# A change to a kernel

A Trainium2 kernel in raw Bass. Each change is traced through the code before it is run; then its result is given, and at the end why.

## The inputs

From the reference program:

~~~python
kernel_name = 'mk_gnn_preln_d2_gnn_r16_4a58ac'
~~~

The reference program's inputs, by name, type and shape:

~~~text
x: float32 [5000, 64]
src: int32 [165000]
dst: int32 [165000]
edge_attr_64: float32 [165000, 64]
edge_weight: float32 [165000]
L0_gnn_encW: float32 [64, 64]
L0_gnn_encb: float32 [64]
L0_gnn_eencW: float32 [64, 64]
L0_gnn_eencb: float32 [64]
L0_gnn_convW1: float32 [4, 64, 128]
L0_gnn_convb1: float32 [4, 128]
L0_gnn_convLnG: float32 [4, 128]
L0_gnn_convLnB: float32 [4, 128]
L0_gnn_convW2: float32 [4, 128, 64]
L0_gnn_convb2: float32 [4, 64]
L0_gnn_t: float32 [4]
L0_gnn_normG: float32 [4, 64]
L0_gnn_normB: float32 [4, 64]
L0_gnn_linW: float32 [64, 64]
L0_gnn_linb: float32 [64]
~~~

## The kernel

This version passes the check below. Parts that the changes do not touch are left out, as marked.

~~~python
from contextlib import ExitStack
import concourse.bass as bass
from concourse import mybir
F32 = mybir.dt.float32
BF16 = mybir.dt.bfloat16
I32 = mybir.dt.int32
ALU = mybir.AluOpType
ACT = mybir.ActivationFunctionType
AX_X = mybir.AxisListType.X
P = 128
N, D, E, L = 5000, 64, 165000, 4
D2 = 2 * D
NT = N // 125
NPAD = P * NT
K = 12
W = P * K
NW = 54
HALF = NW * W
LAST = 4
LW = NW - LAST // 2 + LAST
FULLW = LW - LAST
EPAD = 2 * HALF
GT = 4
NG = K // GT
# ... lines 25 to 35 left out
NC_CHUNK = 5
CT = NT // NC_CHUNK
MC = 10
MT = NT // MC
# ... lines 40 to 43 left out
ROWS = EPAD // W
ROWS_REAL = E // W
assert B_PARTS * K == B_REAL and NPAD == 5120 and CPART * CTILE == FLAT and ZCOLS * P * NW * L == EPAD * D
class Chain:
    def __init__(self, eng, sem, base=0):
        self.eng, self.sem, self.base, self.n = eng, sem, base, 0
    def __call__(self, ins):
        self.n += 1
        ins.then_inc(self.sem, 1)
        self.eng.wait_ge(self.sem, self.base + self.n)
def gnn(nc, x, src, dst, edge_attr, edge_weight, encW, encb, eencW, eencb, W1, b1, lnG, lnB, W2, b2,
# ... lines 55 to 58 left out
    src_tile, wgt_tile, lo_tile, hi_tile = (dram(f"{n}_tile", [EPAD]) for n in ("src", "wgt", "lo", "hi"))
# ... lines 60 to 62 left out
    h_tab = dram("h_tab", [NPAD, D])
# ... lines 64 to 67 left out
    with ExitStack() as whole:
        def sb(name, shape, dt=F32, ctx=whole):
            return ctx.enter_context(nc.sbuf_tensor(name, shape, dt))[tuple([slice(None)] * len(shape))]
        def sem(name):
            return whole.enter_context(nc.semaphore(name))
# ... lines 73 to 76 left out
        last_idx = sb("last_idx", [P, NT], I32)
        first_idx = sb("first_idx", [P, NT], I32)
        win_hot = sb("win_hot", [P, LW])
        patch_i = sb("patch_i", [P, 3], I32)
        cpen = sb("cpen", [1, 1])
        x_acc = sb("x_acc", [P, NT, D])
        xin = sb("xin", [P, NT, D])
        h_cur = sb("h_cur", [P, NT, D])
        W1s = sb("W1s", [D + 1, L, D2])
        W2s = sb("W2s", [D2, L, D])
        lnGs = sb("lnGs", [D2, L])
        lnBs = sb("lnBs", [D2, L])
        ln_eps = sb("ln_eps", [P, 1])
        b2s = sb("b2s", [P, L, D])
        nGs = sb("nGs", [P, L, D])
        nBs = sb("nBs", [P, L, D])
        ts = sb("ts", [P, L])
# ... lines 94 to 99 stand in the diff
        turn = whole.enter_context(nc.psum_tensor("turn", [P, 1024], F32))[:, :]
        ps = [bank[:, i * 512:(i + 1) * 512] for bank, count in ((zl, 3), (rx, 3), (turn, 2)) for i in range(count)]
        with ExitStack() as c:
            dflat_i = sb("dflat_i", [P, FLAT], I32, c)
# ... lines 104 to 108 left out
            row_i = sb("node_row_i", [P, P + 1], I32, c)
            row_t_i = sb("node_col_i", [P, NT], I32, c)
# ... lines 111 to 125 left out
            before = sb("before", [P, NT], F32, c)
# ... lines 127 to 143 left out
            cleared, pool_made, id_made = sem("cleared"), sem("pool_made"), sem("id_made")
            in_dst, in_par, in_x, in_enc, in_bfirst, in_cpen = (
                sem(f"in_{n}") for n in ("dst", "par", "x", "enc", "bfirst", "cpen"))
            out_tabs, out_dst, out_pen, out_h = (
                sem(f"out_{n}") for n in ("tabs", "dst", "pen", "h"))
            dst_f, pen_f, bcnt_ok, bcnt_ps, tiles_ok, cnt_ok = (
                sem(f"has_{n}") for n in ("dstf", "penf", "bcnt", "bcntps", "tiles", "cnt"))
            hots_ok, tiles_ps, end1_ok, prev_ps, before_ps = (
                sem(f"has_{n}") for n in ("hots", "tilesps", "end1", "prevps", "beforeps"))
            xnT_ps, xnT_sb, enc_ps, enc_sb = (
                sem(f"has_{n}") for n in ("xnTps", "xnTsb", "encps", "encsb"))
            g_cleared, norm_v, norm_a, norm_g = (sem(n) for n in ("g_cleared", "norm_v", "norm_a", "norm_g"))
            RG = 5
            in_rows = [sem(f"in_rows{i}") for i in range(RG)]
            set_step = sem("set_step")
            N_CLEAR = 7
            with nc.Block() as block:
# ... lines 161 to 171 stand in the diff
                    sp.wait_ge(pen_f, 1)
                    sp.dma_start(run_pen[0:EPAD].rearrange("(p i) -> p i", i=FLAT), pen[:, :]).then_inc(out_pen, 16)
                    sp.dma_start(run_pen[EPAD:EPAD + 16].unsqueeze(0), pen_end[:, :]).then_inc(out_pen, 16)
                    sp.wait_ge(out_pen, 32)
                    sp.dma_start(cpen_b[:, :], run_pen[HALF:HALF + 1].unsqueeze(0)).then_inc(in_cpen, 16)
                    for k in range(NC_CHUNK):
                        sp.wait_ge(enc_sb, k + 1)
                        sp.dma_start(h_tab.rearrange("(p t) d -> p t d", t=NT)[:, k * CT:(k + 1) * CT, :],
                                     h_cur[:, k * CT:(k + 1) * CT, :]).then_inc(out_h, 16)
                    sp.wait_ge(cleared, N_CLEAR)
                    sp.wait_ge(g_cleared, 1)
                    sp.dma_start(sums[ZROW:ZROW + P, 0:D], ones[:, 0:D]).then_inc(out_tabs, 16)
# ... lines 184 to 189 stand in the diff
                    g.dma_start(b_first_i[:, :], dst[HALF:HALF + 1].partition_broadcast(P)).then_inc(in_bfirst, 16)
                    g.iota(row_i[:, :], [[NT, P + 1]], 0, 0).then_inc(pool_made, 1)
                    g.iota(row_t_i[:, :], [[1, NT]], -NT, 0).then_inc(pool_made, 1)
                    g.iota(node_i[:, :], [[1, NT]], 0, NT).then_inc(pool_made, 1)
                    g.iota(win_i[:, 0:FULLW], [[W, FULLW]], HALF, 0).then_inc(pool_made, 1)
                    g.iota(win_i[:, FULLW:LW + 1], [[W // 2, LAST + 1]], HALF + FULLW * W, 0).then_inc(pool_made, 1)
# ... lines 196 to 208 left out
                                    ALU.mult).then_inc(norm_g, 1)
                    g.wait_ge(tiles_ok, 1)
                    g.wait_ge(out_dst, 32)
# ... lines 212 to 217 stand in the diff
                    for p0, p1 in ((0, 112), (112, N // NT)):
                        a.dma_start(h_cur[p0:p1, :, :].rearrange("p t d -> p (t d)"),
# ... lines 220 to 224 left out
                    a.dma_start(attrW[D:D2, D:D2], eencW).then_inc(in_par, 16)
                    with nc.allow_non_contiguous_dma("columns of parameters, once"):
                        a.dma_start(attrB[0:D, :], eencb.unsqueeze(1)).then_inc(in_par, 16)
                        a.dma_start(attrB[D:D2, :], eencb.unsqueeze(1)).then_inc(in_par, 16)
# ... lines 229 to 235 left out
                    for dest, v in ((nGs, normG), (nBs, normB)):
                        a.dma_start(dest[:, 0:L - 1, :].rearrange("p l d -> p (l d)"),
                                    v[1:L, :].rearrange("l d -> (l d)").partition_broadcast(P)).then_inc(in_par, 16)
                        a.dma_start(dest[:, L - 1, :], v[0, :].partition_broadcast(P)).then_inc(in_par, 16)
# ... lines 240 to 254 left out
                def _(pe):
# ... lines 256 to 295 left out
                def _(v):
# ... lines 297 to 360 left out
                    v.wait_ge(enc_sb, NC_CHUNK)
# ... lines 362 to 370 left out
                    link(v.tensor_tensor(win_hot[:, :], win_le[:, 0:LW], win_le[:, 1:LW + 1], ALU.subtract))
# ... lines 372 to 387 left out
                    link(v.tensor_copy(first_idx[:, :], before[:, :]))
                    link(v.scalar_tensor_tensor(out=cnt_t[:, :], in0=cnt_r[:, :], scalar=-1.0 - ZROW, in1=has[:, :],
# ... lines 390 to 404 stand in the diff
            u = [sb(f"u{i}", [P, W], F32, c) for i in range(2)]
            segmax = sb("segmax", [P, W], F32, c)
# ... lines 407 to 409 left out
            st_all = sb("st_all", [P, 2, 2, K, D2], F32, c)
# ... lines 411 to 413 left out
            wmax = sb("wmax", [P, LW], F32, c)
            wjunk = sb("wjunk", [P, LW], F32, c)
            wmean = sb("wmean", [P, 3, L], F32, c)
            tcur = sb("tcur", [P, 2], F32, c)
            ncur = sb("ncur", [P, 2, D], F32, c)
            lncur = sb("lncur", [D2, 2], F32, c)
            W1c = sb("W1c", [D + 1, D2], F32, c)
            W2c = sb("W2c", [D2, D], F32, c)
            prow = sb("prow", [1, 4, D2], F32, c)
# ... lines 423 to 426 left out
            ptmp = sb("ptmp", [1, 2, D], F32, c)
            pagg = sb("pagg", [1, 2, D], F32, c)
# ... lines 429 to 453 stand in the diff
                sem(n) for n in ("z_ps", "u_ok", "l_ok", "diff_ok", "ex_ok", "max_ok", "sums_ok", "back_ps", "back_sb"))
            dve_step, node_step, centre_step, den_ok, tcur_ok, gather_go = (
                sem(n) for n in ("dve_step", "node_step", "centre_step", "den_ok", "tcur_ok", "gather_go"))
            carry_ok, prow_ps, pold_in, pdiff_ok, pexp_ok, pnew_ok, patched = (
                sem(n) for n in ("carry_ok", "prow_ps", "pold_in", "pdiff_ok", "pexp_ok", "pnew_ok", "patched"))
            hin_ok, hinT_ps, hinT_sb, y_ps, ysum_ok, yroot_ok, y_ok, yT_ps, zT_sb, o_ps = (
                sem(n) for n in ("hin_ok", "hinT_ps", "hinT_sb", "y_ps", "ysum_ok", "yroot_ok", "y_ok", "yT_ps", "zT_sb",
                                 "o_ps"))
            x_ok, xsum_ok, xroot_ok, ha_ok, h_ok, tab_out = (
                sem(n) for n in ("x_ok", "xsum_ok", "xroot_ok", "ha_ok", "h_ok", "tab_out"))
            at_ps, at_sb, heads_zero, load_go = sem("at_ps"), sem("at_sb"), sem("heads_zero"), sem("load_go")
            BU = 2 * NG
            idx_last_in, feat_out = sem("idx_last_in"), [sem(f"feat_out{i}") for i in range(2)]
            FT0 = 16
            LAST_LISTS = sum(E - h * HALF - FULLW * W - s * W // 2 > 0 for s in range(LAST) for h in range(2))
            Z0, U0, L0, M0, S0, BP0, BS0, A0, D0 = DEPTH * NG, NG, 2, 2, 2, 2 * BU, BU + 1, 2, 1
            PAIRS = LW // 2
            FULL_PAIRS = FULLW // 2
            XG_LAYER = 32 * GT * FULLW // DEPTH + 32 * GT // 2 * LAST // DEPTH
# ... lines 473 to 483 left out
            with nc.Block() as block:
                @block.sync
                def _(sp):
# ... lines 487 to 494 left out
                    def load_penalties(g, w, b):
                        sp.wait_ge(max_ok, g + 1)
                        sp.wait_ge(l_ok, g + 1)
                        sp.sem_inc(load_go, 1)
# ... lines 499 to 510 left out
                    def load_small(g, s, b, first):
                        sp.wait_ge(z_ps, NG * g + NG - NG * 2 + Z0)
                        at_ = FULLW * W + s * W // 2
                        if first:
                            for h in range(2):
                                kept = min(max(E - h * HALF - at_, 0), W // 2)
                                n, begin = (kept // (K // 2), h * HALF + at_) if kept else (P, 0)
                                piece = slice(begin, begin + n * K // 2)
                                sp.dma_start(ea[b][0:n, h, 0:K // 2, :], edge_attr[piece, :].rearrange("(p k) f -> p k f", k=K // 2)
                                             ).then_inc(ea_in[b], 16)
                        else:
                            sp.dma_start(turned[b][:, :, 0:GC // 2], feat_v[FULLW + s, :, :, 0:GC // 2]).then_inc(ea_in[b], 16)
                        sp.wait_ge(max_ok, g + 1)
                        sp.wait_ge(l_ok, g + 1)
                        sp.sem_inc(load_go, 1)
                        for h in range(2):
# ... lines 527 to 537 stand in the diff
                            for h in range(2):
                                n = min(max(E - h * HALF - at_, 0), W // 2) // (K // 2)
                                if n:
                                    sp.dma_start(idx_last[0:n, s, h, :], src[h * HALF + at_:h * HALF + at_ + n * K // 2]
                                                 .rearrange("(p k) -> p k", k=K // 2)).then_inc(idx_last_in, 16)
                    halves = sums[0:EPAD, :].rearrange("(h x) c -> h x c", h=2)
                    def store_small(g, s, b):
                        sp.wait_ge(back_sb, BU * (g + 1) + BS0)
                        begin = FULLW * W + s * W // 2
                        sp.dma_start(halves[:, begin:begin + W // 2, :].rearrange("h (p k) c -> p h (k c)", k=K // 2),
                                     st[b][:, :, 0:K // 2, :].rearrange("p h k c -> p h (k c)")).then_inc(st_out[b], 16)
# ... lines 549 to 552 left out
                    head_pieces = run_head[0:EPAD, :].rearrange("(g p i) d -> g p (i d)", g=L * NW, p=P)
                    def clear(g):
                        sp.dma_start(head_pieces[g], zeros[:, :]).then_inc(heads_zero, 16)
                    def store_nodes(k):
# ... lines 557 to 578 stand in the diff
                                load(l * LW + 2 * i + 2 + b, 2 * i + 2 + b, b, first)
                                if first:
                                    keep_features(2 * i + b, b)
                                store(l * LW + 2 * i + b, 2 * i + b, b)
                                clear(l * NW + 2 * i + b)
                        for b in range(2):
                            load_small(l * LW + FULLW + b, b, b, first)
                            if first:
                                keep_features(FULLW - 2 + b, b)
                            store(l * LW + FULLW - 2 + b, FULLW - 2 + b, b)
                            clear(l * NW + FULLW - 2 + b)
                        for b in range(2):
                            load_small(l * LW + FULLW + 2 + b, 2 + b, b, first)
                            if first:
                                keep_features(FULLW + b, b, GT // 2)
                            store_small(l * LW + FULLW + b, b, b)
                            clear(l * NW + FULLW + b)
                        for b in range(2):
                            if first:
                                keep_features(FULLW + 2 + b, b, GT // 2)
                            store_small(l * LW + FULLW + 2 + b, 2 + b, b)
                        for b in range(2):
                            sp.wait_ge(st_out[b], 16 * PAIRS * (l + 1) + 32)
                        sp.dma_start(pold.rearrange("p a d -> p (a d)"), sums[bass.ds(last, 1), :]).then_inc(pold_in, 16)
                        sp.dma_start(hrow[:, :], h_tab[bass.ds(split, 1), :]).then_inc(pold_in, 16)
                        sp.wait_ge(pnew_ok, l + 1)
                        sp.dma_start(h_tab[bass.ds(split, 1), :], hnew[:, :]).then_inc(patched, 16)
                        sp.wait_ge(patched, 32 * l + 16)
                        sp.dma_start(h_cur[:, bass.ds(split_t, 1), :], h_tab.rearrange("(p t) d -> p t d", t=NT)
                                     [:, bass.ds(split_t, 1), :]).then_inc(patched, 16)
                        for b in range(2):
                            sp.wait_ge(feat_out[b], 16 * PAIRS + FT0)
                            load((l + 1) * LW + b, b, b, False)
                        for k in range(MC):
                            sp.wait_ge(h_ok, MC * l + k + 1)
                            store_nodes(k)
                    layer(0, True)
                    with sp.Fori(1, L) as l:
                        layer(l, False)
                    sp.wait_ge(tab_out, 16 * MC * L + 16)
                    sp.wait_ge(out_lists, 16 * 5)
                    sp.wait_ge(out_tabs, 16 * (2 + ACCS))
                    sp.wait_ge(heads_zero, 16 * L * NW)
                    for b in range(2):
                        sp.wait_ge(ea_in[b], 32 * PAIRS + 16 * (PAIRS * (L - 1) + 1))
                        sp.wait_ge(rp_in[b], rp_count(L, 0, GT))
                @block.gpsimd
                def _(g_):
                    def window(g, w, l, b, gt=GT, small=None):
                        if small is None:
                            g_.wait_ge(idx_ok, l * FULLW + w + 1)
                            g_.sem_inc(gather_go, 1)
                        for k in range(NG * gt):
                            if k % gt == 0:
                                g_.wait_ge(z_ps, NG * g + k // gt + 1 - NG * DEPTH + Z0)
                                g_.sem_inc(gather_go, 1)
                            for h in range(2):
# ... lines 636 to 648 stand in the diff
                            g_.wait_ge(st_out[b], 16 * PAIRS * (l + 1) + 32)
                            g_.sem_inc(gather_go, 1)
# ... lines 651 to 656 stand in the diff
                    pe.sem_inc(back_ps, BP0)
                    def forward(g, i, l, b, turn_, place, gt=GT):
                        pe.wait_ge(ea_in[b], ea_count(l, i))
                        first = isinstance(l, int)
                        for gr in range(NG if first else 0):
                            pe.wait_ge(at_sb, NG * g + gr + 1 - 2 + A0)
                            if gr == 0:
                                pe.wait_ge(back_sb, BU * (g - 1) + BS0)
                            for j in range(gt):
                                for h in range(2):
                                    ins = pe.matmul(ps[6 + (b + gr) % 2][h * D:(h + 1) * D, j * P:(j + 1) * P],
                                                    ea[b][:, h, gr * gt + j, :], ident[:, :], start=True, stop=True)
                            ins.then_inc(at_ps, 1)
                        pe.wait_ge(diff_ok, g + D0)
                        for gr in range(NG):
                            if first:
                                pe.wait_ge(at_sb, NG * g + gr + 1 + A0)
                            pe.matmul(ps[gr][:, 0:gt * P], attrW[:, :], (at if first else turned)[b][:, gr, 0:gt * P],
                                      start=True, stop=True)
                            pe.wait_ge(xg_in[place][gr], xg_count(l, turn_, gt, NG * place + gr))
# ... lines 677 to 681 left out
                    def back(g, b, gt=GT):
                        for r in range(BU):
                            gr, s_ = r % NG, r // NG
# ... lines 685 to 694 left out
                    def layer(l):
# ... lines 696 to 709 left out
                        pe.wait_ge(back_sb, BU * (g0 + LW) + BS0)
# ... lines 711 to 714 left out
                        pe.wait_ge(u_ok, NG * (g0 + LW) + U0)
                        pe.wait_ge(patched, 32 * (l + 1))
                        base = MC * l
                        for k in range(MC + 1):
# ... lines 719 to 730 left out
                            if k < MC:
# ... lines 732 to 736 left out
                            if k:
# ... lines 738 to 740 left out
                                for j in range(MT):
                                    ins = pe.matmul(ps[2][:, j * D:(j + 1) * D], zT[:, j * P:(j + 1) * P], W2c[:, :],
                                                    start=True, stop=True)
                                ins.then_inc(o_ps, 1)
                    layer(0)
                    with pe.Fori(1, L) as l:
# ... lines 747 to 753 stand in the diff
                            a.dma_start(dest[r0:r1, :], lst[r0 * W:r1 * W].rearrange("(r i) -> r i", i=W)).then_inc(in_lists, 16)
                        a.dma_start(dest[ROWS_REAL:ROWS, 0:E - whole_rows], lst[whole_rows:E].unsqueeze(0)).then_inc(in_lists, 16)
                    a.sem_inc(u_ok, U0)
                    for b in range(2):
                        a.sem_inc(feat_out[b], FT0)
                    a.sem_inc(at_sb, A0)
                    a.sem_inc(l_ok, L0)
                    a.sem_inc(back_sb, BS0)
                    for b in range(2):
                        a.sem_inc(st_out[b], 32)
                    def logits(g, i, l, b, gt=GT):
                        width = NG * gt * P
                        for gr in range(NG if isinstance(l, int) else 0):
                            a.wait_ge(z_ps, NG * (g - 1) + gr + 1 + Z0)
                            a.wait_ge(at_ps, NG * g + gr + 1)
                            if gr == 0:
                                a.wait_ge(feat_out[b], 16 * i + FT0)
                            a.activation(at[b][:, gr, 0:gt * P], ps[6 + (b + gr) % 2][:, 0:gt * P], ACT.Copy).then_inc(at_sb, 1)
# ... lines 772 to 774 left out
                        for gr in range(NG):
                            a.wait_ge(z_ps, NG * g + gr + 1 + Z0)
# ... lines 777 to 782 left out
                    def empty(g, i, l, b, gt=GT):
                        a.wait_ge(st_out[b], 16 * (l * PAIRS + i) + 32)
                        for r in range(BU):
                            gr, s_ = r % NG, r // NG
# ... lines 787 to 795 left out
                    def layer(l):
# ... lines 797 to 854 left out
                def _(v):
                    lists = idx_full.rearrange("p w h k -> p (w h k)")
                    v.wait_ge(idx_full_in, 32)
                    for b in range(DEPTH):
                        v.tensor_copy(idx[b].rearrange("p h k -> p (h k)"), lists[:, b * 2 * K:(b + 1) * 2 * K]).then_inc(idx_ok, 1)
                    v.sem_inc(max_ok, M0)
                    v.sem_inc(ha_ok, 1)
                    v.sem_inc(sums_ok, S0)
                    v.sem_inc(diff_ok, D0)
                    STEPS = 6
                    def next_lists(w, b):
                        v.tensor_copy(idx[b].rearrange("p h k -> p (h k)"), lists[:, bass.ds(w * 2 * K, 2 * K)]).then_inc(idx_ok, 1)
                    def window(g, w, i, l, b, place, width=W):
                        link = Chain(v, dve_step, g * STEPS)
                        v.wait_ge(l_ok, g + 1 + L0)
                        if width == W:
                            next_lists(w + DEPTH, place)
                        link(v.tensor_tensor_scan(rx[:, 0:width], rp[b][:, 0:width], zl[:, 0:width], carry[:, 0:1], ALU.min, ALU.max))
                        v.tensor_tensor_scan(segmax[:, 0:width][:, ::-1], rp[b][:, 1:width + 1][:, ::-1], rx[:, 0:width][:, ::-1], -BIG,
                                             ALU.min, ALU.max).then_inc(max_ok, 1)
                        v.wait_ge(max_ok, g + 1 + M0)
                        v.tensor_scalar(step[:, :], segmax[:, 0:1], carry[:, 0:1], 0.0, ALU.subtract, ALU.max)
                        v.tensor_copy(wmax[:, w:w + 1] if isinstance(w, int) else wmax[:, bass.ds(w, 1)], segmax[:, 0:1])
                        v.tensor_tensor(rx[:, 0:width], segmax[:, 0:width], zl[:, 0:width], ALU.subtract).then_inc(diff_ok, 1)
                        v.wait_ge(diff_ok, g + 1 + D0)
                        link(v.tensor_copy(carry[:, 0:1], segmax[:, width - 1:width]))
# ... lines 881 to 886 stand in the diff
                                                    op0=ALU.add, op1=ALU.mult))
                        v.tensor_tensor_scan(num[b][:, 0:width], keep[b][:, 0:width], rx[:, 0:width], start2[:, 1:2],
                                             ALU.mult, ALU.add).then_inc(sums_ok, 1)
                        v.wait_ge(sums_ok, g + 1 + S0)
                        link(v.tensor_copy(carry[:, 1:2], den[b][:, width - 1:width]))
# ... lines 892 to 897 stand in the diff
                    for n, (mat, parts, width) in enumerate(((W1s, D + 1, D2), (W2s, D2, D), (b2s, P, D))):
                        mean = wmean[0:parts, n, :]
                        link(v.tensor_reduce(mean, mat[:, :, :], AX_X, ALU.add))
                        link(v.tensor_scalar(mean, mean, 1.0 / width, None, ALU.mult))
                        link(v.tensor_tensor(mat[:, :, :], mat[:, :, :], mean.unsqueeze(2).broadcast_to([parts, L, width]),
                                             ALU.subtract))
                    v.memset(hinT[D:D + 1, :], 1.0)
                    def by_edge(t):
                        return t.rearrange("r (p j) -> r p j", j=K)
                    def by_tile(t):
                        return t.rearrange("r (j p) -> r p j", j=K)
# ... lines 909 to 911 left out
                    link(v.tensor_copy(by_edge(src_t), by_tile(src_i)))
                    v.tensor_copy(by_edge(off_t), by_tile(wgt_n))
                    link(v.tensor_scalar(lo_t[:, :], src_t[:, :], 1.0 / NT, 0.5 / NT - 0.5, ALU.mult, ALU.add))
# ... lines 915 to 917 left out
                    link(v.scalar_tensor_tensor(out=hi_t[:, :], in0=lo_t[:, :], scalar=-float(NT), in1=src_t[:, :],
# ... lines 919 to 926 left out
                        else:
                            ins.then_inc(lists_ok, 1)
# ... lines 929 to 936 stand in the diff
                    v.wait_ge(lin_ok, 1)
                    v.wait_ge(idx_full_in, 16 * 6)
                    with v.Fori(0, L) as l:
# ... lines 940 to 942 left out
                        v.tensor_copy(W1c[:, :], W1s[:, bass.ds(l, 1), :].rearrange("k l m -> k (l m)"))
                        v.tensor_copy(W2c[:, :], W2s[:, bass.ds(l, 1), :].rearrange("k l m -> k (l m)"))
                        v.wait_ge(ha_ok, MC * l + 1)
                        v.tensor_copy(ncur[:, 0:1, :], nGs[:, bass.ds(l, 1), :])
                        v.tensor_copy(ncur[:, 1:2, :], nBs[:, bass.ds(l, 1), :])
                        v.tensor_copy(lncur[:, 0:1], lnGs[:, bass.ds(l, 1)])
                        v.tensor_copy(lncur[:, 1:2], lnBs[:, bass.ds(l, 1)])
                        v.tensor_tensor(x_acc[:, :, :], x_acc[:, :, :], b2s[:, bass.ds(l, 1), :].broadcast_to([P, NT, D]),
                                        ALU.add)
                        link(v.tensor_copy(tcur[:, 0:1], ts[:, bass.ds(l, 1)]))
                        v.tensor_scalar(tcur[:, 1:2], tcur[:, 0:1], EPS, None, ALU.mult).then_inc(tcur_ok, 1)
                        with v.Fori(0, FULLW // DEPTH) as i:
                            for n in range(DEPTH):
                                window(l * LW + DEPTH * i + n, DEPTH * i + n, DEPTH // 2 * i + n // 2, l, n % 2, n)
                        for s in range(LAST):
                            window(l * LW + FULLW + s, FULLW + s, FULL_PAIRS + s // 2, l, s % 2, None, W // 2)
                        v.wait_ge(dve_step, (l + 1) * LW * STEPS)
# ... lines 960 to 964 left out
                        link(v.tensor_tensor(pmax[:, :], prow[:, 0, 0:D], prow[:, 3, D:D2], ALU.max))
                        v.tensor_tensor(pdiff[:, 0, :], pmax[:, :], prow[:, 0, 0:D], ALU.subtract)
                        v.tensor_tensor(pdiff[:, 1, :], pmax[:, :], prow[:, 3, D:D2], ALU.subtract).then_inc(pdiff_ok, 1)
# ... lines 968 to 973 left out
                        link(v.reciprocal(pagg[:, :, :], pair[:, :, 0, :]))
                        link(v.tensor_tensor(pagg[:, :, :], pair[:, :, 1, :], pagg[:, :, :], ALU.mult))
                        link(v.tensor_tensor(pagg[:, 0, :], pagg[:, 0, :], pagg[:, 1, :], ALU.subtract))
                        v.tensor_tensor(hnew[:, :], hrow[:, :], pagg[:, 0, :], ALU.add).then_inc(pnew_ok, 1)
                        base = MC * l
                        for k in range(MC + 3):
                            if k < MC:
                                cs = slice(k * MT, (k + 1) * MT)
                                v.wait_ge(dn_in[k], dn_count(l))
                                if k > 1:
                                    v.wait_ge(hinT_ps, base + k - 1)
                                agg = hin[:, k % 2, :, :]
                                link(v.reciprocal(agg, dn[:, cs, 0:D]))
                                v.tensor_tensor(agg, dn[:, cs, D:D2], agg, ALU.mult).then_inc(hin_ok, 1)
                            if 1 < k < MC + 2:
# ... lines 989 to 992 left out
                            if 0 < k <= MC:
# ... lines 994 to 997 left out
                                v.tensor_tensor(y[:, :, :], ps[6 + (k - 1) % 2].rearrange("p (t d) -> p t d", d=D2),
                                                yinv.unsqueeze(2).broadcast_to([P, MT, D2]), ALU.mult).then_inc(y_ok, 1)
# ... lines 1000 to 1012 left out
        with ExitStack() as c:
# ... lines 1014 to 1047 left out
            fclr, ftri, ftrash, fT_ps, fT_sb, fo_ps, fo_ok, f_step, fh_ok, h2_out = (
                sem(f"f_{n}") for n in ("clr", "tri", "trash", "Tps", "Tsb", "ops", "ook", "step", "hok", "h2out"))
            fc_ok, fsum_ok, froot_ok = (sem(f"f_{n}") for n in ("centred", "sum", "root"))
            hd_in, ls_in, run_in = ([sem(f"{n}{i}") for i in range(2)] for n in ("hd_in", "ls_in", "run_in"))
            added = [sem(f"added{i}") for i in range(ACCS)]
            heads_out, hdT_ps, kept_ok, scan_ok, gh_ps, gh_sb = (
                sem(n) for n in ("heads_out", "hdT_ps", "kept_ok", "scan_ok", "gh_ps", "gh_sb"))
            eq_ok, merged_ps, v_sb, tgt_ok, m_step, scat_go, landed = (
                sem(n) for n in ("eq_ok", "merged_ps", "v_sb", "tgt_ok", "m_step", "scat_go", "landed"))
            z_ok, zsum_ps = sem("z_ok"), sem("zsum_ps")
            tab_in, tab_sum, out_ok = [sem("tab_in0"), sem("tab_in1")], sem("tab_sum"), sem("out_ok")
# ... lines 1059 to 1068 left out
            with nc.Block() as block:
                @block.sync
                def _(sp):
# ... lines 1072 to 1077 left out
                    def load_lists(w, b):
                        sp.wait_ge(scan_ok, NG * w - NG + SC0)
                        for h in range(2):
                            sp.dma_start(rp[b][h * D:(h + 1) * D, :], run_pen[bass.ds(h * HALF + w * W, W)]
                                         .partition_broadcast(D)).then_inc(run_in[b], 16)
                        sp.wait_ge(tgt_ok, w + 1)
                        sp.sem_inc(load_go, 1)
                        for h in range(2):
                            piece = bass.ds(h * HALF + w * W, W)
                            for dest, lst in ((sf, src_tile), (wl, wgt_tile), (lol, lo_tile), (hil, hi_tile)):
                                sp.dma_start(dest[b][:, h, :], lst[piece].rearrange("(p k) -> p k", k=K)).then_inc(ls_in[b], 16)
                            sp.dma_start(srcB[b][:, h, :], src_flat[bass.ds(h * HALF + w * W, W)]
                                         .partition_broadcast(P)).then_inc(ls_in[b], 16)
                    for b in range(2):
                        load_lists(b, b)
                    sp.wait_ge(fh_ok, MC)
# ... lines 1094 to 1113 left out
                    sp.dma_start(out.rearrange("(p t) d -> p (t d)", t=NT),
                                 xin[0:N // NT, :, :].rearrange("p t d -> p (t d)")).then_inc(out_ok, 16)
                    sp.wait_ge(out_ok, 16)
                @block.gpsimd
                def _(g_):
                    g_.sem_inc(landed, 1)
                    g_.iota(trash_i[:, :], [[1, 1]], TRASH, 1).then_inc(ftrash, 1)
                    g_.iota(row_i[:, :], [[1, P]], 0, 0).then_inc(ftrash, 1)
                    g_.wait_ge(fclr, 1)
                    g_.affine_select(out=tri[:, :], in_=tri[:, :], compare_op=ALU.is_gt, fill=0.0, base=0,
                                     pattern=[[-1, P]], channel_multiplier=1).then_inc(ftri, 1)
                    for t_ in range(NT):
                        if t_ % MT == 0:
                            g_.wait_ge(fh_ok, t_ // MT + 1)
                        g_.indirect_dma_start(run_head[:, :], bass.IndirectOffsetOnAxis(
                            ap=first_idx[:, t_:t_ + 1], axis=0), h_cur[:, t_, :], None).then_inc(heads_out, 16)
                    def scatter(w, b, first=False):
                        g_.wait_ge(tgt_ok, w + 1 + T0)
                        g_.sem_inc(scat_go, 1)
                        for t_ in range(ST):
                            if t_ % TB == 0:
                                g_.wait_ge(v_sb, NB * w + t_ // TB + 1 + V0)
                                g_.sem_inc(scat_go, 1)
                            i, r = t_ % ACCS, t_ // ACCS
                            if not first or r:
                                g_.wait_ge(added[i], 16 * (WRITES[i] * w + r))
                                g_.sem_inc(landed if t_ == ACCS - 1 else scat_go, 1)
                            elif t_ == ACCS - 1:
                                g_.sem_inc(landed, 1)
# ... lines 1143 to 1151 left out
                def _(pe):
                    pe.sem_inc(merged_ps, MP0)
                    pe.sem_inc(hdT_ps, HP0)
                    pe.sem_inc(gh_ps, GP0)
                    pe.sem_inc(zsum_ps, ZS0)
# ... lines 1157 to 1170 left out
                    pe.wait_ge(fo_ok, MC)
# ... lines 1172 to 1211 left out
                    def window(w, b, nxt, second):
                        for n in range(XT - 1):
                            if n < NB:
                                merge(w, b, n)
                            if n < NG - 1 and nxt is not None:
                                heads_of(w + 1, nxt, 1 - b, n + 1)
                            add_up(w, b, n)
                        if nxt is not None:
                            for g in range(NG):
                                rows_of(w + 1, 1 - b, g)
                        if second is not None:
                            heads_of(w + 2, second, b, 0)
                        add_up(w, b, XT - 1)
# ... lines 1225 to 1235 left out
                def _(a):
                    a.sem_inc(v_sb, V0)
                    a.sem_inc(gh_sb, GS0)
# ... lines 1239 to 1285 left out
                def _(v):
                    v.sem_inc(tgt_ok, T0)
                    v.sem_inc(scan_ok, SC0)
                    v.sem_inc(z_ok, Z0)
# ... lines 1290 to 1370 left out
                    def window(w, i, b, nxt):
                        link = Chain(v, m_step, (w + 1) * MS)
                        for n in range(XT):
                            spread_out(w, b, n)
                            if nxt is None:
                                continue
                            if n < NG:
                                spread(w + 1, 1 - b, n)
                            compare(w + 1, nxt, 1 - b, n, link)
                            if n == NG:
                                hots(w + 1, nxt, 1 - b, link)
                        if nxt is not None:
                            targets(w + 1, 1 - b, link)
                            assert link.n == MS, link.n
# ... lines 1385 to 1403 left out
                    for i in range(ACCS):
                        v.wait_ge(tab_in[i % 2], 16 * (i // 2 + 1))
                        v.tensor_tensor(xin[:, :, :], xin[:, :, :], tabs[i % 2][:, :, :], ALU.add).then_inc(tab_sum, 1)
# ... lines 1407 to 1429 left out
~~~

## The check

Each version is built for the chip and then run in the instruction-level simulator with its race detector on. The run must end, and the outputs must be finite and agree with the reference within bounds. A version can fail by a data race, a semaphore race, a deadlock, NaN or inf, wrong values, a read of memory that it has not written, or a refusal by the build. The simulator fills memory that was never written with NaN and refuses most reads of bytes that still belong to an earlier tile.

## Change 1, to the kernel above

~~~diff
--- before.py
+++ after.py
@@ -94,6 +94,11 @@
         linWs = sb("linWs", [D, D])
         linbs = sb("linbs", [P, D])
         stats = sb("stats", [P, 3, NT])
+        DEPTH = 4
+        idx_full = sb("idx_full", [P, FULLW + DEPTH, 2, K], I32)
+        xg = [sb("xg0", [P, K, 2, D])]
+        xg_in = [[sem(f"xg_in{i}_{gr}") for gr in range(NG)] for i in range(DEPTH)]
+        idx_full_in = sem("idx_full_in")
         zeros = sb("zeros", [P, ZCOLS])
         zl = whole.enter_context(nc.psum_tensor("zl", [P, W], F32))[:, :]
         rx = whole.enter_context(nc.psum_tensor("rx", [P, W], F32))[:, :]
@@ -161,11 +166,17 @@
                 @block.sync
                 def _(sp):
                     real = (P - 1) * FLAT
+                    def load_lists(place, w0, w1):
+                        for h in range(2):
+                            begin = h * HALF + w0 * W
+                            sp.dma_start(idx_full[:, place:place + w1 - w0, h, :], src[begin:begin + (w1 - w0) * W]
+                                         .rearrange("(w p k) -> p w k", p=P, k=K)).then_inc(idx_full_in, 16)
                     sp.wait_ge(cleared, 1)
                     for p0, p1 in ((0, 112), (112, P - 1)):
                         sp.dma_start(dflat_i[p0:p1, :], dst[p0 * FLAT:p1 * FLAT].rearrange("(p i) -> p i", i=FLAT)
                                      ).then_inc(in_dst, 16)
                     sp.dma_start(dflat_i[P - 1:P, 0:FLAT_REAL], dst[real:E].unsqueeze(0)).then_inc(in_dst, 16)
+                    load_lists(0, 0, DEPTH)
                     sp.wait_ge(dst_f, 1)
                     sp.dma_start(dst_tab[0:TILES, :].rearrange("(p j) e -> p (j e)", p=P), dflat[:, :]).then_inc(out_dst, 16)
                     sp.dma_start(dst_tab[TILES:TILES + 1, :], padrow[:, :]).then_inc(out_dst, 16)
@@ -184,6 +195,8 @@
                     sp.dma_start(sums[ZROW:ZROW + P, D:D2], zero[:, 0:D]).then_inc(out_tabs, 16)
                     for a in acc:
                         sp.dma_start(a.rearrange("(p t) d -> p (t d)", p=P), zero[:, :]).then_inc(out_tabs, 16)
+                    load_lists(DEPTH, DEPTH, FULLW)
+                    load_lists(FULLW, 0, DEPTH)
                     sp.wait_ge(out_h, 16 * NC_CHUNK)
                 @block.gpsimd
                 def _(g):
@@ -212,6 +225,12 @@
                     for t in range(NT):
                         g.indirect_dma_start(rows[:, t, :], None, dst_tab[:, :], bass.IndirectOffsetOnAxis(
                             ap=cnt_i[:, t:t + 1], axis=0)).then_inc(in_rows[t * RG // NT], 16)
+                    g.wait_ge(out_h, 16 * NC_CHUNK)
+                    g.wait_ge(idx_full_in, 32)
+                    for t in range(K):
+                        for h in range(2):
+                            g.indirect_dma_start(xg[0][:, t, h, :], None, h_tab[:, :], bass.IndirectOffsetOnAxis(
+                                ap=idx_full[:, 0, h, t:t + 1], axis=0)).then_inc(xg_in[0][t // GT], 16)
                 @block.scalar
                 def _(a):
                     a.wait_ge(cleared, 2)
@@ -390,15 +409,13 @@
                                                 op0=ALU.add, op1=ALU.mult))
                     link(v.tensor_scalar(cnt_t[:, :], cnt_t[:, :], float(ZROW), None, ALU.add))
                     link(v.tensor_copy(last_idx[:, :], cnt_t[:, :]))
-        DEPTH = 4
         with ExitStack() as c:
-            xg = [sb(f"xg{i}", [P, K, 2, D], F32, c) for i in range(DEPTH)]
+            xg += [sb(f"xg{i}", [P, K, 2, D], F32, c) for i in range(1, DEPTH)]
             ea = [sb(f"ea{i}", [P, 2, K, D], F32, c) for i in range(2)]
             at = [sb(f"at{i}", [P, NG, GC], F32, c) for i in range(2)]
             turned = [e.rearrange("p h k d -> p (h k d)").rearrange("p (g c) -> p g c", c=GC) for e in ea]
             idx = [sb(f"idx{i}", [P, 2, K], I32, c) for i in range(DEPTH)]
-            idx_full = sb("idx_full", [P, FULLW + DEPTH, 2, K], I32, c)
-            idx_ok, idx_full_in = sem("idx_ok"), sem("idx_full_in")
+            idx_ok = sem("idx_ok")
             idx_last = sb("idx_last", [P, LAST, 2, K // 2], I32, c)
             rp = [sb(f"rp{i}", [P, W + 1], BF16, c) for i in range(2)]
             keep = [sb(f"keep{i}", [P, W], BF16, c) for i in range(2)]
@@ -429,25 +446,25 @@
             hrow = sb("hrow", [1, D], F32, c)
             hnew = sb("hnew", [1, D], F32, c)
             dn = st_all.rearrange("p b h k c -> p (b h k) c")[:, 0:NT, :]
-            hin = sb("hin", [P, 2, MT, D], F32, c)
+            node_room = sb("node_room", [P, 3 * MT * P], F32, c)
+            hin = node_room[:, 0:MT * P].rearrange("p (n t d) -> p n t d", n=2, d=D)
             hinT = sb("hinT", [D + 1, MT * P], F32, c)
-            y = sb("y", [P, MT, D2], F32, c)
+            y = node_room[:, MT * P:2 * MT * P].rearrange("p (t d) -> p t d", d=D2)
             sqjunk = sb("sqjunk", [P, MT, D2], BF16, c)
             yroot = sb("yroot", [P, 2, MT], F32, c)
             xroot = sb("xroot", [P, 2, MT], F32, c)
             yinv = sb("yinv", [P, MT], F32, c)
             xinv = sb("xinv", [P, MT], F32, c)
-            zT = sb("zT", [D2, MT * P], F32, c)
+            zT = node_room[:, 2 * MT * P:3 * MT * P]
             src_i = segmax[0:ROWS, :].bitcast(I32)
             src_n = den[0][0:ROWS, :]
             wgt_n = den[1][0:ROWS, :]
-            src_t = xin.rearrange("p t d -> p (t d)")[0:ROWS, 0:W]
+            src_t = node_room[0:ROWS, 0:W]
             lo_t = num[0][0:ROWS, :]
             hi_t = num[1][0:ROWS, :]
             off_t = x_acc.rearrange("p t d -> p (t d)")[0:ROWS, 0:W]
             pads_ok, in_lists, list_step, lists_ok, out_lists, fx_in, lin_ok = (
                 sem(n) for n in ("pads_ok", "in_lists", "list_step", "lists_ok", "out_lists", "fx_in", "lin_ok"))
-            xg_in = [[sem(f"xg_in{i}_{gr}") for gr in range(NG)] for i in range(DEPTH)]
             ea_in, rp_in, st_out = (
                 [sem(f"{n}{i}") for i in range(2)] for n in ("ea_in", "rp_in", "st_out"))
             z_ps, u_ok, l_ok, diff_ok, ex_ok, max_ok, sums_ok, back_ps, back_sb = (
@@ -527,11 +544,6 @@
                             begin = h * HALF + at_
                             sp.dma_start(rp[b][h * D:(h + 1) * D, 0:W // 2 + 1], run_pen[begin:begin + W // 2 + 1]
                                          .partition_broadcast(D)).then_inc(rp_in[b], 16)
-                    def load_lists(place, w0, w1):
-                        for h in range(2):
-                            begin = h * HALF + w0 * W
-                            sp.dma_start(idx_full[:, place:place + w1 - w0, h, :], src[begin:begin + (w1 - w0) * W]
-                                         .rearrange("(w p k) -> p w k", p=P, k=K)).then_inc(idx_full_in, 16)
                     def load_small_lists():
                         for s in range(LAST):
                             at_ = FULLW * W + s * W // 2
@@ -557,22 +569,17 @@
                         sp.dma_start(h_tab.rearrange("(p t) d -> p t d", t=NT)[:, k * MT:(k + 1) * MT, :],
                                      h_cur[:, k * MT:(k + 1) * MT, :]).then_inc(tab_out, 16)
                     sp.sem_inc(tab_out, 16)
-                    load_lists(0, 0, DEPTH)
                     load(0, 0, 0, True)
                     load(1, 1, 1, True)
-                    sp.wait_ge(pads_ok, 3)
-                    load_lists(DEPTH, DEPTH, FULLW)
-                    load_lists(FULLW, 0, DEPTH)
+                    sp.wait_ge(pads_ok, 4)
                     load_small_lists()
+                    sp.dma_start(xin[0:N // NT, :, :].rearrange("p t d -> p (t d)"),
+                                 x.rearrange("(p t) d -> p (t d)", t=NT)).then_inc(fx_in, 16)
                     tiled = "(r i) -> r i"
                     sp.wait_ge(lists_ok, 1)
                     for n, (dest, lst) in enumerate(((src_flat, src_n), (src_tile, src_t), (wgt_tile, wgt_n), (lo_tile, lo_t),
                                                      (hi_tile, hi_t))):
                         sp.dma_start(dest.rearrange(tiled, i=W), lst[:, :]).then_inc(out_lists, 16)
-                    sp.wait_ge(out_lists, 16 * 5)
-                    sp.wait_ge(pads_ok, 4)
-                    sp.dma_start(xin[0:N // NT, :, :].rearrange("p t d -> p (t d)"),
-                                 x.rearrange("(p t) d -> p (t d)", t=NT)).then_inc(fx_in, 16)
                     def layer(l, first):
                         with sp.Fori(0, FULL_PAIRS - 1) as i:
                             for b in range(2):
@@ -636,13 +643,16 @@
                                 g_.indirect_dma_start(xg[b][:, k, h, :], None, h_tab[:, :], bass.IndirectOffsetOnAxis(
                                     ap=idx[b][:, h, k:k + 1] if small is None else idx_last[:, small, h, k:k + 1],
                                     axis=0)).then_inc(xg_in[b][k // gt], 16)
-                    with g_.Fori(0, L) as l:
-                        g_.wait_ge(tab_out, 16 * MC * l + 16)
-                        g_.sem_inc(gather_go, 1)
-                        g_.wait_ge(idx_last_in, 16 * LAST_LISTS)
-                        with g_.Fori(0, FULLW // DEPTH) as i:
+                    def layer(l):
+                        if not isinstance(l, int):
+                            g_.wait_ge(tab_out, 16 * MC * l + 16)
+                            g_.sem_inc(gather_go, 1)
+                        for b in range(1 if isinstance(l, int) else 0, DEPTH):
+                            window(l * LW + b, b, l, b)
+                        with g_.Fori(1, FULLW // DEPTH) as i:
                             for b in range(DEPTH):
                                 window(l * LW + DEPTH * i + b, DEPTH * i + b, l, b)
+                        g_.wait_ge(idx_last_in, 16 * LAST_LISTS)
                         for s in range(LAST):
                             window(l * LW + FULLW + s, None, l, s, GT // 2, s)
                         for b in range(2):
@@ -651,6 +661,9 @@
                         for t_ in range(NT):
                             g_.indirect_dma_start(dn[:, t_, :], None, sums[:, :], bass.IndirectOffsetOnAxis(
                                 ap=last_idx[:, t_:t_ + 1], axis=0)).then_inc(dn_in[t_ // MT], 16)
+                    layer(0)
+                    with g_.Fori(1, L) as l:
+                        layer(l)
                 @block.tensor
                 def _(pe):
                     pe.sem_inc(z_ps, Z0)
@@ -747,7 +760,7 @@
                         layer(l)
                 @block.scalar
                 def _(a):
-                    a.wait_ge(pads_ok, 3)
+                    a.wait_ge(pads_ok, 4)
                     whole_rows = ROWS_REAL * W
                     for dest, lst in ((src_i, src), (wgt_n, edge_weight)):
                         for r0, r1 in ((0, 96), (96, ROWS_REAL)):
@@ -881,6 +894,7 @@
                         v.wait_ge(ex_ok, g + 1)
                         link(v.tensor_scalar(start2[:, :], carry[:, 1:3], step[:, :], None, ALU.mult))
                         v.wait_ge(back_ps, BU * (g - 1) + BP0)
+                        v.wait_ge(out_lists, 16 * 5)
                         v.tensor_tensor_scan(den[b][:, 0:width], keep[b][:, 0:width], rx[:, 0:width], start2[:, 0:1],
                                              ALU.mult, ALU.add).then_inc(den_ok, 1)
                         link(v.scalar_tensor_tensor(out=rx[:, 0:width], in0=u[b][:, 0:width], scalar=EPS, in1=rx[:, 0:width],
@@ -892,6 +906,7 @@
                         link(v.tensor_copy(carry[:, 2:3], num[b][:, width - 1:width]))
                     v.memset(src_i[96:ROWS, :], 0).then_inc(pads_ok, 1)
                     v.memset(idx_last[:, :, :, :], 0).then_inc(pads_ok, 1)
+                    v.memset(xin[96:P, :, :], 0.0).then_inc(pads_ok, 1)
                     v.memset(wgt_n[96:ROWS, :], 0.0).then_inc(pads_ok, 1)
                     v.memset(ln_eps[:, :], LN_EPS)
                     link = Chain(v, centre_step)
@@ -929,8 +944,6 @@
                     PER_LAYER = 9 + MC * 4
                     v.wait_ge(lists_ok, 1)
                     v.memset(x_acc[:, :, :], 0.0)
-                    v.wait_ge(out_lists, 16 * 5)
-                    v.memset(xin[96:P, :, :], 0.0).then_inc(pads_ok, 1)
                     v.wait_ge(fx_in, 16)
                     v.tensor_tensor(xin[:, :, :], xin[:, :, :], linbs.unsqueeze(1).broadcast_to([P, NT, D]), ALU.add
                                     ).then_inc(lin_ok, 1)
~~~

### Trace

1. Hunks in order.
 - Hunk 1: DEPTH, `idx_full`, `xg[0]`, `xg_in` and `idx_full_in` move to the `whole` scope.
 - Hunk 2: sync, first block, gains `load_lists` and calls `load_lists(0, 0, DEPTH)`.
 - Hunk 3: sync then calls `load_lists(DEPTH, DEPTH, FULLW)` and `load_lists(FULLW, 0, DEPTH)`.
 - Hunk 4: gpsimd, first block, waits `out_h` and `idx_full_in` 32, then gathers window 0 into `xg[0]`.
 - Hunk 5: `xg1..3` stay local; local `idx_full` goes.
 - Hunk 6: `node_room` holds `hin`, `y`, `zT` and `src_t`; local `xg_in` goes.
 - Hunks 7 and 8: the second block's list loads go; sync waits `pads_ok` 4 and loads `xin` before `lists_ok`.
 - Hunks 9 and 10: gpsimd's layer 0 skips window 0 and the `tab_out` wait.
 - Hunk 11: scalar waits `pads_ok` 4.
 - Hunks 12 to 14: vector waits `out_lists` 80 inside `window`; the `xin` memset moves up to third on `pads_ok`.

2. Shapes of the room. NT = 40 and MC = 10, so MT = 4. The room has 3·4·128 = 1536 columns, equal to W = 128·12. `hin` takes 2·4·64 = 512, `y` takes 4·128 = 512, `zT` takes 512 on D2 = 128 partitions. `src_t` is [108, 1536], exactly the whole width. All views fit.

3. Does a node-phase write hit `src_t` while its store is in flight? The store increments `out_lists`. Vector waits `v.wait_ge(out_lists, 16 * 5)` in every window, and all windows of layer 0 precede `agg`, the first `hin` write. `y` is written later on vector, and `zT` depends on y through `yT_ps`. The five stores are the only increments of `out_lists`, so 80 is the full total. Closed by that wait.

4. The other stored views: `src_n` = den[0], `wgt_n` = den[1], `lo_t` = num[0], `hi_t` = num[1]. The wait stands before the first `den` scan, and `num` follows on the same queue. `segmax` (`src_i`) is written earlier in the window, but it is not among the five stored sources, and scalar's loads into it precede the list work. `x_acc` (`off_t`) is not stored either. Sound. Sync issues these stores after `lists_ok`, with nothing before them that needs a window: `load(0..)` and `load(1..)` wait `max_ok` and `l_ok` at 1 and 2, and both start at 2. No cycle there.

5. `pads_ok`: src_i, idx_last, xin, wgt_n give 1, 2, 3, 4 on vector. Both waits are now 4, the full total, so the `xin` load follows the memset of rows 96 to 127. `fx_in` 16 is one DMA, and the last wait before its issue is `pads_ok` 4. Closed.

6. Window 0's early gather: the increments on `xg_in[0][t // GT]` are 4·2·16 = 128 per group, with 3 groups over 12 values of t, the same as a window gives. `h_tab` is complete, since `out_h` 80 is the total of 5 chunk stores. In the second block `range(1, DEPTH)` takes windows 1 to 3, and w = 1 waits `idx_ok` 2 out of the initial 4. `Fori(1, 13)` covers windows 4 to 51 with FULLW = 52. For layers 1 to 3, b starts at 0 and `tab_out` is waited. `idx_last_in` is waited before the small windows. The counts hold.

7. `idx_full` places: [0,4) from windows 0 to 3, [4,52) from 4 to 51, [52,56) from 0 to 3. That makes six DMAs and 96 in all, matching vector's `16 * 6`. The bytes all have writers.

8. Can other increments meet gpsimd's wait of 32? The first `load_lists` issues two DMAs (h = 0, 1), 16 each. The next four are issued by sync after waits on `dst_f`, `pen_f`, `out_pen`, `enc_sb`, `cleared` and `g_cleared`. Their names and printed producers concern dst, penalties, encoding and clears; none is shown waiting on `idx_full_in`. Sync itself never waits on `idx_full_in`. The only printed wait on it in this block is gpsimd's, after all 40 row gathers and `out_h`.

9. Does that gpsimd wait come before the later loads are issued? Gpsimd needs `out_h` 80. Sync issues the fifth `h_tab` store, then the `sums` and `acc` stores, then the four list loads, and only afterwards waits `out_h`. Nothing goes back from gpsimd's wait to sync. So up to six DMAs, 96 increments, may be outstanding or landed when 32 is tested.

10. Does queue order save it? As the Trainium skill's DMA page states, completion is not FIFO per issuing engine, and two in-flight DMAs sharing a semaphore can fill each other's counts; an intermediate value does not tell which bytes landed. The gather reads `idx_full[:, 0, h, t:t+1]` behind this wait. In timing the first two loads almost surely land long before, but sync does not wait on `idx_full_in` before it issues the later loads.

11. How was it before? Vector waited `idx_full_in` 32 at the top of its block, then made the `pads_ok` memsets; sync waited `pads_ok` 3 before the four later loads. That chain put the later increments behind the wait of 32. Hunk 3 drops it. Vector's `v.wait_ge(idx_full_in, 32)` at the second block's start also remains partial, since the first block ends without a full wait on 96. The same partial wait has a second site there.

12. Rest. Gather offsets are int32 [P,1] columns on gpsimd, like the row gathers. WAR on `xg[0]`: window 4 waits `z_ps` as before. Space: the first and third scopes gain 6144 B for `xg0` plus 56·24·4 = 5376 B for `idx_full`; the totals cannot be formed with the allocations left out. The second scope adds nothing net: `node_room` equals the three tensors it replaces.

13. Weighing. Moved buffers, counts and the room alias close. The fault met first is likely the partial wait at 32 on `idx_full_in` in the first block, with four later DMAs raising the same semaphore. It is a property of the ordering, not of one schedule, so a race detector should report it although the values would likely come out right. An unordered read of `idx_full` would be its consequence and ranks behind it; a space refusal is a smaller possibility. The forecast is a semaphore race.

Verdict before the run: it fails with a semaphore race (chance of passing: 14 in 100).

### Result

The version passed the check. It also gave the right result on a Trainium2 chip.

## Why change 1 passed

A near version failed with a data race:

~~~text
RaceCondition: Single-core race (core 0)
WRITE(den0) without proper synchronization with prior op READ(den0) that updates out_lists to 16, but this WRITE only waited on out_lists >= 0. The prior op is SDMA packets on HWDGE queue of SP (qSPDynamicHW) engines 0,1,2,3,4,5,6,7,8,9,10,11 (#40 on engine 0).
Prior Instruction I-734 :  SP DMACopy wait:S[lists_ok]>=1 out=[dt.float32@src_flat_set:[[1536, 108], [1, 1536]]] in=[dt.float32@den0_set:[[1536, 108], [1, 1536]]] queue=qSPDynamicHW mode=Copy oob_is_err=True cce_op=AluOpType.bypass single_packet=False ant_dge_precooked=True  update:S[out_lists]+=16
[cut]
~~~

From that version to this one:

~~~diff
--- before.py
+++ after.py
@@ -895,4 +895,5 @@
                         link(v.tensor_scalar(start2[:, :], carry[:, 1:3], step[:, :], None, ALU.mult))
                         v.wait_ge(back_ps, BU * (g - 1) + BP0)
+                        v.wait_ge(out_lists, 16 * 5)
                         v.tensor_tensor_scan(den[b][:, 0:width], keep[b][:, 0:width], rx[:, 0:width], start2[:, 0:1],
                                              ALU.mult, ALU.add).then_inc(den_ok, 1)
@@ -989,5 +990,4 @@
                         v.tensor_tensor(hnew[:, :], hrow[:, :], pagg[:, 0, :], ALU.add).then_inc(pnew_ok, 1)
                         base = MC * l
-                        v.wait_ge(out_lists, 16 * 5)
                         for k in range(MC + 3):
                             if k < MC:
~~~

The most exposed place is the early reuse of buffers that sync is still storing. `src_n`, `wgt_n`, `lo_t` and `hi_t` are views of `den` and `num`. Before the change, vector had `v.wait_ge(out_lists, 16 * 5)` ahead of its `xin` memset, and so ahead of every window. The change drops this wait at that place and moves the memset up.

The near version waited only before the node loop, which protects `src_t` in `node_room` but comes after all windows. Its message names the pair: WRITE(den0) against the read of den0 by the DMA to `src_flat`, with `out_lists >= 0` waited.

In the passing version the wait stands directly before the `den` scan. Five stores of 16 make 80, the full total, so no partial count can meet it. Vector's order carries the wait on to `num` and to the first `hin` write. The stores follow `lists_ok`, made before the windows, so no cycle is seen in the printed lines. The rule comes from the message and the DMA page: before vector overwrites the source of one of sync's DMAs, a wait must show that DMA complete, here the full count.

The wait of 32 on `idx_full_in` passed too. Why the checker accepts it is not shown. By the DMA page a partial count on a semaphore shared by DMAs in flight together does not tell which bytes landed; the correct chip run does not prove that ordering safe either.

The trace in hindsight. Step 13 went wrong: "a race detector should report it although the values would likely come out right". Step 10 had taken from the DMA page a real rule about completion order. Step 13 then assumed that the checker applies it to `g.wait_ge(idx_full_in, 32)`, without any evidence on how the checker judges several DMAs of one queue.

The printed code gave reason for less certainty. Both early loads and all four later ones are issued by `sp`, each with 128 partitions outermost, and the later four follow waits for `dst_f`, `out_pen`, `enc_sb` and `cleared`. That makes bad values improbable. The partial wait does stand in the passing version, at both sites the trace named.

Steps 3 and 4 closed the place where the near version failed, with the right line and the right total. They did not name the removed wait before the `xin` memset that had guarded it. The recounted shapes and sums hold.

To carry over. When a wait for outgoing DMAs moves later or goes away with a removed block, list every buffer those DMAs read, aliases included, and place the full-count wait before the first overwrite of any of them. Treat a partial count on a semaphore shared by several DMAs as a risk, unless the uncounted ones are issued behind the wait or behind the completion of the counted ones.
